# Expert-attention weights split once, kept in DRAM and reloaded for later batches; new bounds for the reciprocal safety test

A Trainium2 kernel in raw Bass, reviewed for correctness before it was run.

## The reference

~~~python
import numpy as np
import jax
import jax.numpy as jnp
def _softmax(x, axis=-1):
    return jax.nn.softmax(x, axis=axis)
def _gelu(x):
    return jax.nn.gelu(x, approximate=True)
def _silu(x):
    return jax.nn.silu(x)
def _sigmoid(x):
    return jax.nn.sigmoid(x)
def _layernorm(x, axis=-1, eps=1e-05):
    m = jnp.mean(x, axis=axis, keepdims=True)
    v = jnp.var(x, axis=axis, keepdims=True)
    return (x - m) / jnp.sqrt(v + eps)
def _scatter_add(tgt, idx, src, axis=0):
    return tgt.at[idx].add(src)
def _segment_sum(src, seg, n):
    return jax.ops.segment_sum(src, seg, n)
kernel_name = 'mk_seq_postln_d2_jaxref_r8_f1b02a'
def setup_inputs(seed: int=0):
    np.random.seed(seed)
    _w = jnp.asarray
    def _L0_attn_setup():
        import jax, jax.numpy as jnp
        import numpy as np
        NUM_HEADS = 16
        EMBED_DIM = 128
        def _linear_attention(x, Wq, bq, Wk, bk, Wv, bv, Wo, bo):
            B, S, D = x.shape
            H = NUM_HEADS
            hd = D // H
            v = (x @ Wv + bv).reshape(B, S, H, hd)
            q = (x @ Wq + bq).reshape(B, S, H, hd)
            k = (x @ Wk + bk).reshape(B, S, H, hd)
            q = jax.nn.elu(q) + 1.0
            k = jax.nn.elu(k) + 1.0
            qT = q.transpose(1, 0, 2, 3)
            kT = k.transpose(1, 0, 2, 3)
            vT = v.transpose(1, 0, 2, 3)
            s0 = jnp.zeros((B, H, hd, hd), dtype=x.dtype)
            z0 = jnp.zeros((B, H, hd), dtype=x.dtype)
            def step(carry, qkv):
                s, z = carry
                q_i, k_i, v_i = qkv
                s = s + jnp.einsum('bhd,bhm->bhdm', k_i, v_i)
                z = z + k_i
                qs = jnp.einsum('bhd,bhdm->bhm', q_i, s)
                qz = jnp.einsum('bhd,bhd->bh', q_i, z)[..., None]
                return ((s, z), qs / (qz + 1e-06))
            (_, _), values = jax.lax.scan(step, (s0, z0), (qT, kT, vT))
            values = values.transpose(1, 0, 2, 3).reshape(B, S, D)
            return values @ Wo + bo
        key = jax.random.key(seed)
        ks = jax.random.split(key, 6)
        B, S, D = (4, 256, EMBED_DIM)
        sc = 1.0 / np.sqrt(D)
        return {'x': jax.random.normal(ks[0], (B, S, D), dtype=jnp.float32), 'mask': jnp.ones((B, S), dtype=jnp.int32), 'Wq': jax.random.normal(ks[1], (D, D), dtype=jnp.float32) * sc, 'bq': jnp.zeros((D,), dtype=jnp.float32), 'Wk': jax.random.normal(ks[2], (D, D), dtype=jnp.float32) * sc, 'bk': jnp.zeros((D,), dtype=jnp.float32), 'Wv': jax.random.normal(ks[3], (D, D), dtype=jnp.float32) * sc, 'bv': jnp.zeros((D,), dtype=jnp.float32), 'Wo': jax.random.normal(ks[4], (D, D), dtype=jnp.float32) * sc, 'bo': jnp.zeros((D,), dtype=jnp.float32)}
    _L0_attn_in = _L0_attn_setup()
    def _L0_ffn_setup():
        import jax, jax.numpy as jnp
        import numpy as np
        B, T, DIM = (4, 128, 128)
        H, E, DH, K = (8, 5, 64, 3)
        def _topk_mask(s, k):
            idx = jax.lax.top_k(s, k)[1]
            return jnp.sum(jax.nn.one_hot(idx, s.shape[-1], dtype=s.dtype), axis=-2)
        key = jax.random.key(seed)
        ks = jax.random.split(key, 6)
        w = lambda k, shape: jax.random.normal(k, shape, jnp.float32) * 0.02
        return {'x': jax.random.normal(ks[0], (B, T, DIM), jnp.float32), 'Wq': w(ks[1], (DIM, H * E * DH)), 'Wkv': w(ks[2], (DIM, 2 * H * E * DH)), 'Ws': w(ks[3], (DIM, H * E)), 'Wd': w(ks[4], (DIM, H * E)), 'Wo': w(ks[5], (DH, E * DIM))}
    _L0_ffn_in = _L0_ffn_setup()
    def _L1_attn_setup():
        import jax, jax.numpy as jnp
        import numpy as np
        import math
        D_MODEL = 128
        N_HEADS = 16
        HEAD_DIM = D_MODEL // N_HEADS
        def rotary_embedding(dim, seq_len):
            inv_freq = 1.0 / 10000.0 ** (jnp.arange(0, dim, 2, dtype=jnp.float32) / dim)
            t = jnp.arange(seq_len, dtype=jnp.float32)
            freqs = t[:, None] * inv_freq[None, :]
            return jnp.concatenate((freqs, freqs), axis=-1)
        def apply_rope(x, rope):
            x1 = x[..., ::2]
            x2 = x[..., 1::2]
            ang = rope[..., ::2]
            c, s = (jnp.cos(ang), jnp.sin(ang))
            o1 = x1 * c - x2 * s
            o2 = x1 * s + x2 * c
            return jnp.stack((o1, o2), axis=-1).reshape(x.shape)
        key = jax.random.key(seed)
        ks = jax.random.split(key, 9)
        d = D_MODEL
        sc = 1.0 / math.sqrt(d)
        return {'x': jax.random.normal(ks[0], (2, 256, d), dtype=jnp.float32), 'Wq': jax.random.normal(ks[1], (d, d), dtype=jnp.float32) * sc, 'bq': jax.random.normal(ks[2], (d,), dtype=jnp.float32) * 0.02, 'Wk': jax.random.normal(ks[3], (d, d), dtype=jnp.float32) * sc, 'bk': jax.random.normal(ks[4], (d,), dtype=jnp.float32) * 0.02, 'Wv': jax.random.normal(ks[5], (d, d), dtype=jnp.float32) * sc, 'bv': jax.random.normal(ks[6], (d,), dtype=jnp.float32) * 0.02, 'Wo': jax.random.normal(ks[7], (d, d), dtype=jnp.float32) * sc, 'bo': jax.random.normal(ks[8], (d,), dtype=jnp.float32) * 0.02}
    _L1_attn_in = _L1_attn_setup()
    def _L1_ffn_setup():
        import jax, jax.numpy as jnp
        import numpy as np
        CAPACITY = 0.5
        key = jax.random.key(seed)
        ks = jax.random.split(key, 7)
        b, s, d, h = (4, 1024, 128, 512)
        sc_r = 1.0 / np.sqrt(d)
        sc_1 = 1.0 / np.sqrt(d)
        sc_2 = 1.0 / np.sqrt(h)
        return {'x': jax.random.normal(ks[0], (b, s, d), dtype=jnp.float32), 'w_r': jax.random.uniform(ks[1], (d, 1), jnp.float32, -sc_r, sc_r), 'b_r': jax.random.uniform(ks[2], (1,), jnp.float32, -sc_r, sc_r), 'W1': jax.random.uniform(ks[3], (d, h), jnp.float32, -sc_1, sc_1), 'b1': jax.random.uniform(ks[4], (h,), jnp.float32, -sc_1, sc_1), 'W2': jax.random.uniform(ks[5], (h, d), jnp.float32, -sc_2, sc_2), 'b2': jax.random.uniform(ks[6], (d,), jnp.float32, -sc_2, sc_2)}
    _L1_ffn_in = _L1_ffn_setup()
    _d = {'L0_attn_x': _L0_attn_in['x'], 'L0_attn_mask': _L0_attn_in['mask'], 'L0_attn_Wq': _L0_attn_in['Wq'], 'L0_attn_bq': _L0_attn_in['bq'], 'L0_attn_Wk': _L0_attn_in['Wk'], 'L0_attn_bk': _L0_attn_in['bk'], 'L0_attn_Wv': _L0_attn_in['Wv'], 'L0_attn_bv': _L0_attn_in['bv'], 'L0_attn_Wo': _L0_attn_in['Wo'], 'L0_attn_bo': _L0_attn_in['bo'], 'L0_ffn_Wq': _L0_ffn_in['Wq'], 'L0_ffn_Wkv': _L0_ffn_in['Wkv'], 'L0_ffn_Ws': _L0_ffn_in['Ws'], 'L0_ffn_Wd': _L0_ffn_in['Wd'], 'L0_ffn_Wo': _L0_ffn_in['Wo'], 'L1_attn_Wq': _L1_attn_in['Wq'], 'L1_attn_bq': _L1_attn_in['bq'], 'L1_attn_Wk': _L1_attn_in['Wk'], 'L1_attn_bk': _L1_attn_in['bk'], 'L1_attn_Wv': _L1_attn_in['Wv'], 'L1_attn_bv': _L1_attn_in['bv'], 'L1_attn_Wo': _L1_attn_in['Wo'], 'L1_attn_bo': _L1_attn_in['bo'], 'L1_ffn_w_r': _L1_ffn_in['w_r'], 'L1_ffn_b_r': _L1_ffn_in['b_r'], 'L1_ffn_W1': _L1_ffn_in['W1'], 'L1_ffn_b1': _L1_ffn_in['b1'], 'L1_ffn_W2': _L1_ffn_in['W2'], 'L1_ffn_b2': _L1_ffn_in['b2']}
    _x0 = _d['L0_attn_x']
    _d['L0_attn_x'] = jax.random.normal(jax.random.fold_in(jax.random.key(seed), 1), (4, 1024, 128), dtype=_x0.dtype)
    del _x0
    return _d
def reference(L0_attn_x, L0_attn_mask, L0_attn_Wq, L0_attn_bq, L0_attn_Wk, L0_attn_bk, L0_attn_Wv, L0_attn_bv, L0_attn_Wo, L0_attn_bo, L0_ffn_Wq, L0_ffn_Wkv, L0_ffn_Ws, L0_ffn_Wd, L0_ffn_Wo, L1_attn_Wq, L1_attn_bq, L1_attn_Wk, L1_attn_bk, L1_attn_Wv, L1_attn_bv, L1_attn_Wo, L1_attn_bo, L1_ffn_w_r, L1_ffn_b_r, L1_ffn_W1, L1_ffn_b1, L1_ffn_W2, L1_ffn_b2):
    def _L0_attn_ref(x, mask, Wq, bq, Wk, bk, Wv, bv, Wo, bo):
        import jax, jax.numpy as jnp
        import numpy as np
        NUM_HEADS = 16
        EMBED_DIM = 128
        def _linear_attention(x, Wq, bq, Wk, bk, Wv, bv, Wo, bo):
            B, S, D = x.shape
            H = NUM_HEADS
            hd = D // H
            v = (x @ Wv + bv).reshape(B, S, H, hd)
            q = (x @ Wq + bq).reshape(B, S, H, hd)
            k = (x @ Wk + bk).reshape(B, S, H, hd)
            q = jax.nn.elu(q) + 1.0
            k = jax.nn.elu(k) + 1.0
            qT = q.transpose(1, 0, 2, 3)
            kT = k.transpose(1, 0, 2, 3)
            vT = v.transpose(1, 0, 2, 3)
            s0 = jnp.zeros((B, H, hd, hd), dtype=x.dtype)
            z0 = jnp.zeros((B, H, hd), dtype=x.dtype)
            def step(carry, qkv):
                s, z = carry
                q_i, k_i, v_i = qkv
                s = s + jnp.einsum('bhd,bhm->bhdm', k_i, v_i)
                z = z + k_i
                qs = jnp.einsum('bhd,bhdm->bhm', q_i, s)
                qz = jnp.einsum('bhd,bhd->bh', q_i, z)[..., None]
                return ((s, z), qs / (qz + 1e-06))
            (_, _), values = jax.lax.scan(step, (s0, z0), (qT, kT, vT))
            values = values.transpose(1, 0, 2, 3).reshape(B, S, D)
            return values @ Wo + bo
        return _linear_attention(x, Wq, bq, Wk, bk, Wv, bv, Wo, bo)
    def _L0_ffn_ref(x, Wq, Wkv, Ws, Wd, Wo):
        import jax, jax.numpy as jnp
        import numpy as np
        B, T, DIM = (4, 128, 128)
        H, E, DH, K = (8, 5, 64, 3)
        def _topk_mask(s, k):
            idx = jax.lax.top_k(s, k)[1]
            return jnp.sum(jax.nn.one_hot(idx, s.shape[-1], dtype=s.dtype), axis=-2)
        b, t, _ = x.shape
        scale = DH ** (-0.5)
        ss = jax.nn.sigmoid(x @ Ws).reshape(b, t, H, E)
        sd = jax.nn.sigmoid(x @ Wd).reshape(b, t, H, E)
        ms = _topk_mask(ss, K)
        md = _topk_mask(sd, K)
        ss_g = ss * ms
        sd_g = sd * md
        q5 = (x @ Wq).reshape(b, t, H, E, DH)
        kv = (x @ Wkv).reshape(b, t, 2, H, E, DH)
        k5, v5 = (kv[:, :, 0], kv[:, :, 1])
        q = jnp.einsum('bthed,bthe->bhtd', q5, sd_g)
        k = jnp.einsum('bthed,bthe->bhtd', k5, ss_g)
        v = jnp.einsum('bthed,bthe->bhtd', v5, ss_g)
        attn = jax.nn.softmax(jnp.einsum('bhid,bhjd->bhij', q * scale, k), axis=-1)
        out = jnp.einsum('bhij,bhjd->bihd', attn, v)
        o5 = jnp.einsum('bthd,dm->bthm', out, Wo).reshape(b, t, H, E, DIM)
        return jnp.einsum('bthem,bthe->btm', o5, md)
    def _L1_attn_ref(x, Wq, bq, Wk, bk, Wv, bv, Wo, bo):
        import jax, jax.numpy as jnp
        import numpy as np
        import math
        D_MODEL = 128
        N_HEADS = 16
        HEAD_DIM = D_MODEL // N_HEADS
        def rotary_embedding(dim, seq_len):
            inv_freq = 1.0 / 10000.0 ** (jnp.arange(0, dim, 2, dtype=jnp.float32) / dim)
            t = jnp.arange(seq_len, dtype=jnp.float32)
            freqs = t[:, None] * inv_freq[None, :]
            return jnp.concatenate((freqs, freqs), axis=-1)
        def apply_rope(x, rope):
            x1 = x[..., ::2]
            x2 = x[..., 1::2]
            ang = rope[..., ::2]
            c, s = (jnp.cos(ang), jnp.sin(ang))
            o1 = x1 * c - x2 * s
            o2 = x1 * s + x2 * c
            return jnp.stack((o1, o2), axis=-1).reshape(x.shape)
        B, S, d = x.shape
        H, Dh = (N_HEADS, HEAD_DIM)
        q = (x @ Wq + bq).reshape(B, S, H, Dh).transpose(0, 2, 1, 3)
        k = (x @ Wk + bk).reshape(B, S, H, Dh).transpose(0, 2, 1, 3)
        v = (x @ Wv + bv).reshape(B, S, H, Dh).transpose(0, 2, 1, 3)
        rope = rotary_embedding(Dh, S)
        q = apply_rope(q, rope)
        k = apply_rope(k, rope)
        scores = jnp.einsum('bhqd,bhkd->bhqk', q, k) / math.sqrt(Dh)
        attn = jax.nn.softmax(scores, axis=-1)
        out = jnp.einsum('bhqk,bhkd->bhqd', attn, v)
        out = out.transpose(0, 2, 1, 3).reshape(B, S, d)
        return out @ Wo + bo
    def _L1_ffn_ref(x, w_r, b_r, W1, b1, W2, b2):
        import jax, jax.numpy as jnp
        import numpy as np
        CAPACITY = 0.5
        b, s, d = x.shape
        k = int(CAPACITY * s)
        weights = (jnp.einsum('bsd,do->bso', x, w_r) + b_r).squeeze(-1)
        top_vals, _ = jax.lax.top_k(weights, k)
        threshold = top_vals[:, -1]
        selected = weights > threshold[:, None]
        hidden = jax.nn.gelu(jnp.einsum('bsd,dh->bsh', x, W1) + b1, approximate=False)
        blk = jnp.einsum('bsh,hd->bsd', hidden, W2) + b2
        m = selected[..., None]
        return jnp.where(m, blk, x)
    x = L0_attn_x
    x = _layernorm(x + _L0_attn_ref(x, L0_attn_mask, L0_attn_Wq, L0_attn_bq, L0_attn_Wk, L0_attn_bk, L0_attn_Wv, L0_attn_bv, L0_attn_Wo, L0_attn_bo), axis=-1)
    x = _layernorm(x + _L0_ffn_ref(x, L0_ffn_Wq, L0_ffn_Wkv, L0_ffn_Ws, L0_ffn_Wd, L0_ffn_Wo), axis=-1)
    x = _layernorm(x + _L1_attn_ref(x, L1_attn_Wq, L1_attn_bq, L1_attn_Wk, L1_attn_bk, L1_attn_Wv, L1_attn_bv, L1_attn_Wo, L1_attn_bo), axis=-1)
    x = _layernorm(x + _L1_ffn_ref(x, L1_ffn_w_r, L1_ffn_b_r, L1_ffn_W1, L1_ffn_b1, L1_ffn_W2, L1_ffn_b2), axis=-1)
    return x
_drawn_inputs = setup_inputs
def setup_inputs(seed=0):
    import zlib
    import numpy as np
    out = dict(_drawn_inputs(seed))
    spreads = {'L0_attn_bq': (0.0, 2.0),
     'L0_attn_bk': (0.0, 2.0),
     'L0_attn_bv': (0.0, 0.1),
     'L0_attn_bo': (0.0, 0.1)}
    factors = {'L0_attn_Wq': 2.916,
     'L0_ffn_Wq': 39.509,
     'L0_ffn_Ws': 11.964,
     'L0_ffn_Wd': 9.933,
     'L1_attn_bq': 29.261,
     'L1_attn_bk': 24.505,
     'L1_attn_bo': 2.744,
     'L1_ffn_b1': 4.469,
     'L1_ffn_b2': 3.119}
    for name, (base, spread) in spreads.items():
        noise = np.random.default_rng([zlib.crc32(name.encode()), seed]).standard_normal(out[name].shape)
        drawn = base * np.exp(spread * noise) if base else spread * noise
        out[name] = jnp.asarray(drawn.astype(out[name].dtype))
    for name, factor in factors.items():
        out[name] = (out[name] * factor).astype(out[name].dtype)
    return out
~~~

## The kernel before

This version passed the check below.

Parts that the change does not touch are left out, as marked.

~~~python
import concourse.bass as bass
from concourse import mybir
from contextlib import ExitStack, nullcontext
F32 = mybir.dt.float32
F32R = mybir.dt.float32r
BF16 = mybir.dt.bfloat16
I32 = mybir.dt.int32
ALU = mybir.AluOpType
ACT = mybir.ActivationFunctionType
AX = mybir.AxisListType
P = 128
B, T, D = 4, 1024, 128
NT = T // P
HALF = 512
LN_EPS = 1e-5
H = 16
HD = D // H
ONE = 1
class Steps:
    def __init__(self, eng, sem, base=0):
        self.eng, self.sem, self.base, self.n = eng, sem, base, 0
    def done(self, ins):
# ... lines 23 to 48 left out
                                    ALU.mult, ALU.add))
    for _ in range(3):
        st.link(nc.vector.tensor_tensor(half_step, rs[:, :], rs[:, :], ALU.mult))
        st.link(nc.vector.scalar_tensor_tensor(half_step, half_step, -0.5, var, ALU.mult, ALU.mult))
        st.link(nc.vector.scalar_tensor_tensor(rs[:, :], half_step, 1.5, rs[:, :], ALU.add, ALU.mult))
        yield
    for half in range(2):
        for t in range(4 * half, 4 * half + 4):
            st.done(nc.vector.tensor_scalar(out[:, t, :], y[:, t, :], mv[:, t, 0:1], rs[:, t:t + 1],
                                            ALU.subtract, ALU.mult))
        yield
def layer_norm(nc, st, y, out, stats, mv, rs, tmp):
    st.settle()
    for _ in layer_norm_parts(nc, st, y, out, stats, mv, rs, tmp):
        pass
LN_PARTS = 8
LN_STEPS = 3 * NT + 3 + 9
class Signals:
    def __init__(self, nc):
        self.nc, self.held, self.handles = nc, ExitStack(), []
    def names(self, tag):
        def sem(name):
            self.handles.append(self.held.enter_context(self.nc.semaphore(tag + name)))
            return self.handles[-1]
        return sem
    def clear(self, eng):
        numbers = sorted(handle.num for handle in self.handles)
        first = 0
        for n in range(1, len(numbers) + 1):
            if n == len(numbers) or numbers[n] != numbers[n - 1] + 1:
                eng.sem_clear(range(numbers[first], numbers[n - 1] + 1))
                first = n
    def release(self):
        self.held.close()
class Programs:
    def sync(self, body):
        self.sync_body = body
    def gpsimd(self, body):
        self.gpsimd_body = body
    def scalar(self, body):
        self.scalar_body = body
    def tensor(self, body):
        self.tensor_body = body
    def vector(self, body):
        self.vector_body = body
SAFE_LOW, SAFE_HIGH = 1e-18, 1e18
def only_if(eng, flag):
    return eng.If(eng.value_load(flag[0:1, 2:3], min_val=0, max_val=1))
def safe_parts(nc, dve, judged, recips, ok, good):
    nc.vector.tensor_scalar(ok, recips, SAFE_LOW, None, ALU.is_ge).then_inc(judged, 1)
    yield
    dve.wait_ge(judged, 1)
    nc.vector.scalar_tensor_tensor(ok, recips, SAFE_HIGH, ok, ALU.is_le, ALU.mult).then_inc(judged, 1)
    yield
    dve.wait_ge(judged, 2)
    nc.vector.reduce_sum(good[:, 0:1], ok, AX.X).then_inc(judged, 1)
def turn_counts(nc, pe, judged, good, ident, row):
    pe.wait_ge(judged, 3)
    nc.tensor.matmul(row, good[:, 0:1], ident[:, :], start=True, stop=True).then_inc(judged, 1)
def raise_flag(nc, dve, judged, row, total, count, flag):
    dve.wait_ge(judged, 4)
    nc.vector.reduce_sum(total[0:1, 0:1], row, AX.X).then_inc(judged, 1)
    dve.wait_ge(judged, 5)
    nc.vector.tensor_scalar(flag, total[0:1, 0:1], float(count), None, ALU.is_lt).then_inc(judged, 1)
    dve.wait_ge(judged, 6)
class ExpertFront:
    NH, E, DH, TOP = 8, 5, 64, 3
    NG = 2 * NH
    HALF_W = 3 * DH // 2 * E
    GATE_STEPS = 2 + 4 + 2 * (E - 1) + 4 + 1 + 4
    HALVES = ((0, HALF), (HALF, T))
    def __init__(self, nc, ctx, signals, I, tag):
        NH, E, NG = self.NH, self.E, self.NG
        self.nc, self.I, self.tag = nc, I, tag
        held = lambda name, shape: ctx.enter_context(nc.sbuf_tensor(tag + name, shape, F32))
        self.picked, self.xT = held("picked", [P, 2, NT, NH * E]), held("xT", [P, T])
        self.base = self.end = nc.sbuf_base
        sb, sem = self.place, signals.names(tag)
        self.w = sb("w", [P, 2, 2, 2, self.HALF_W], F32R)
        self.raw_w = sb("raw_w", [P, 2, self.HALF_W])
        self.wg = sb("wg", [P, NG * E])
        self.xh, self.xl = sb("xh", [P, 2, T], F32R), sb("xl", [P, 2, T], F32R)
        self.gate = sb("gate", [P, NT, NG * E])
        self.g15 = sb("g15", [P, 2, NT, NH, 3, E])
        self.beats = sb("beats", [P, NT * NG, E, E], BF16)
        self.mask = sb("mask", [P, NT * NG, E])
        self.w_in, self.raw_in, self.w_high, self.w_low = map(sem, ("w_in", "raw_in", "w_high", "w_low"))
        self.clear, self.x_high, self.x_low, self.steps = map(sem, ("clear", "x_high", "x_low", "steps"))
    def place(self, name, shape, dt=F32):
        tensor = self.nc.alloc_sbuf_tensor_at(self.tag + name, shape, dt, offset=self.end)
        size = 2 if dt == BF16 else 4
        for n in shape[1:]:
            size *= n
        self.end += -(-size // 32) * 32
        return tensor.ap()
    def load_gates(self, sp):
        at = self.NH * self.E
        sp.dma_start(self.wg[:, 0:at], self.I["L0_ffn_Ws"]).then_inc(self.w_in, 16)
        sp.dma_start(self.wg[:, at:], self.I["L0_ffn_Wd"]).then_inc(self.w_in, 16)
    def load_weights(self, sp, n, h):
        if n:
            sp.wait_ge(self.w_low, n)
        sp.dma_start(self.raw_w[:, :, :], self.I["L0_ffn_W"][h]).then_inc(self.raw_in, 16)
    def high_weights(self, act, n, par):
        act.wait_ge(self.raw_in, 16 * (n + 1))
        self.nc.scalar.copy(self.w[:, par, 0, :, :], self.raw_w[:, :, :]).then_inc(self.w_high, 1)
    def low_weights(self, pool, n, par):
        pool.wait_ge(self.w_high, n + 1)
        self.nc.gpsimd.tensor_tensor(self.w[:, par, 1, :, :], self.raw_w[:, :, :], self.w[:, par, 0, :, :].bitcast(F32), ALU.subtract).then_inc(self.w_low, 1)
    def zero_beats(self):
        self.nc.gpsimd.memset(self.beats[:, :, :, :], 0.0).then_inc(self.clear, 1)
    def exps(self, r, bank):
        return self.nc.scalar.activation(self.gate[:, 4 * r:4 * r + 4, :], bank[:, 0:4 * self.NG * self.E].rearrange("p (t c) -> p t c", t=4), ACT.Exp, scale=-1.0)
    def split_high(self, b):
        for lo, hi in self.HALVES:
            self.nc.scalar.copy(self.xh[:, b % 2, lo:hi], self.xT[:, lo:hi]).then_inc(self.x_high, 1)
    def split_low(self, dve, b):
        for r, (lo, hi) in enumerate(self.HALVES):
            dve.wait_ge(self.x_high, 2 * b + r + 1)
            self.nc.vector.tensor_tensor(self.xl[:, b % 2, lo:hi], self.xT[:, lo:hi], self.xh[:, b % 2, lo:hi].bitcast(F32), ALU.subtract).then_inc(self.x_low, 1)
    def gate_parts(self, dve, b, shares_done=None):
        nc, gate, beats, mask, picked = self.nc, self.gate, self.beats, self.mask, self.picked
        NH, E, NG, DH = self.NH, self.E, self.NG, self.DH
        st = Steps(dve, self.steps, self.GATE_STEPS * b)
        gb = gate[:, :, :]
        st.done(nc.vector.tensor_scalar(gb, gb, 1.0, None, ALU.add))
        yield
        st.settle_apart()
        for t in range(0, NT, 2):
            st.done(nc.vector.reciprocal(gb[:, t:t + 2, :], gb[:, t:t + 2, :]))
            yield
        st.settle()
        g = gb.rearrange("p t (g e) -> p (t g) e", e=E)
        for e in range(E):
            for lo, hi, op in ((0, e, ALU.is_ge), (e + 1, E, ALU.is_gt)):
                if lo < hi:
                    st.done(nc.vector.tensor_tensor(beats[:, :, e, lo:hi], g[:, :, lo:hi], g[:, :, e:e + 1].broadcast_to([P, NT * NG, hi - lo]), op))
                    yield
        st.settle()
        for c in range(0, NT * NG, NT * NG // 4):
            some = slice(c, c + NT * NG // 4)
            st.done(nc.vector.reduce_sum(mask[:, some, :], beats[:, some, :, :], AX.X))
            yield
        st.settle()
        st.done(nc.vector.tensor_scalar(mask[:, :, :], mask[:, :, :], float(self.TOP), None, ALU.is_lt))
        yield
        st.settle()
        m = mask[:, :, :].rearrange("p (t s g) e -> p t s (g e)", t=NT, s=2)
        if shares_done is not None:
            dve.wait_ge(*shares_done)
        st.done(nc.vector.tensor_copy(picked[:, b % 2, :, :], m[:, :, 1, :]))
# ... lines 200 to 209 left out
def linear_into(nc, x_dram, out, ps, ident, I, place, signals, front):
    ctx = ExitStack()
    with ctx:
        sb = lambda name, shape, dt=F32: ctx.enter_context(nc.sbuf_tensor("a_" + name, shape, dt))
        sem = signals.names("a_")
        NJ = HD + 1
        SPENT = 4 * (4 * T + (B - 1) * NT * D)
# ... lines 217 to 240 left out
        MOMENT_STEPS, NEWTON_STEPS = 2 * NT + 2, 14
        FRONT = [("turn_x", 0), ("turn_x", 1), ("q", 0), ("k", 0), ("q", 1), ("k", 1)]
# ... lines 243 to 270 left out
        def _(sp):
# ... lines 272 to 289 left out
            for n in range(2):
                front.load_weights(sp, n, n)
        @block.gpsimd
        def _(pool):
# ... lines 294 to 579 left out
def switch_attention(nc, x, kept, ps, ident, I, place, signals, past, front, lead, recips, with_max, tag):
    NH, E, DH, TOP = 8, 5, 64, 3
    ED = E * DH
    U = 2 * NT
    HD2 = DH // 2
    HALF_W = 3 * HD2 * E
    NG = 2 * NH
    HALVES = ((0, HALF), (HALF, T))
    SPLIT = ((0, 0), (1, 0), (0, 1))
    ctx = ExitStack()
    with ctx:
        sb = lambda name, shape, dt=F32: ctx.enter_context(nc.sbuf_tensor(tag + name, shape, dt))
# ... lines 592 to 597 left out
        w, wg, xh, xl, g15, picked, xT = front.w, front.wg, front.xh, front.xl, front.g15, front.picked, front.xT
        gated = sb("gated", [P, 2, 2, HALF_W])
        assert lead is None or lead.needs <= nc.sbuf_base
        tok = sb("tok", [P, 4, 3, NT, DH])
# ... lines 602 to 619 left out
        if with_max:
            mx, neg_max = sb("mx", [P, NT]), sb("neg_max", [1, T])
            max_ps, max_rdy, neg_ps, neg_rdy = map(sem, ("max_ps", "max", "neg_ps", "neg"))
        w_in, w_low, clear, x_low, steps = front.w_in, front.w_low, front.clear, front.x_low, front.steps
        wo_in, x_kept = sem("wo_in"), sem("x_kept")
        xT_ps, xT_sb, gate_ps, gate_exp = map(sem, ("xT_ps", "xT_sb", "gate_ps", "gate_exp"))
        proj_ps, mult, tok_rdy = map(sem, ("proj_ps", "mult", "tok_rdy"))
        turn_ps, high_rdy, k_low, q_low = map(sem, ("turn_ps", "high", "k_low", "q_low"))
        swapped = [sem("swapped0"), sem("swapped1")]
# ... lines 629 to 642 left out
        SHARES = NT * E
        MOMENT_STEPS, NEWTON_STEPS = 2 * NT + 2, 14
        GATE_STEPS = front.GATE_STEPS
        OUT_STEPS = 10
        Z_COPIES = 8
        WAYS = len(proj_b)
# ... lines 649 to 653 left out
        def run_periods(eng, period):
            def batch(b, first, last):
                for h in range(NH):
                    period(b * NH + h, b, h, h % 2,
                           before=(b - 1, NH - 1) if h == 0 else (b, h - 1),
                           ahead=(h + 2) % NH,
                           start=first and h == 0,
                           has_next=not (last and h == NH - 1),
                           projecting=not (last and h >= NH - 2),
                           splitting=not (last and h + 3 >= NH),
                           slots=slots_of(b, h, first, last),
                           norm_last=not first,
                           gates_next=not last)
            batches(eng, batch)
        def lead_pieces(n, p):
            return () if lead is None else lead.AT.get((n - (B * NH - 2), p), ())
        def last_z(half):
            return probs[:, 2 * half:2 * half + 2, :].rearrange("p a n -> p (a n)")[:, 0:3 * HALF].rearrange("p (k n) -> p k n", k=3)
        def last_y(half):
            return psum[:, half, 0:HALF]
        SLOTS = ("2A", "2B", "3A", "3B")
        def slots_of(b, h, first, last):
            if h == 0 and not last:
                return {slot: ("prepare", b + 1, k) for k, slot in enumerate(SLOTS)}
            if 1 <= h <= 3 and not first:
                return {slot: ("out", b - 1, k) for slot, k in zip(SLOTS, range(4 * (h - 1), min(4 * h, OUT_STEPS)))}
            return {}
        def copies_before(b, k):
            return Z_COPIES * b + k - k // 5
        block = ctx.enter_context(place)
        @block.sync
        def _(sp):
            if kept is not None:
                sp.dma_start(kept[:, :, :], x[:, :, :]).then_inc(x_kept, 16)
            if not ready:
                front.load_gates(sp)
                for n in range(2):
                    front.load_weights(sp, n, n)
            for e in range(E):
                at = DH * (e % 2)
                sp.dma_start(wo[at:at + DH, e // 2, :], I["L0_ffn_Wo"][:, e * D:(e + 1) * D]).then_inc(wo_in, 16)
            front.load_weights(sp, 2, 2)
            def swap_keys(n):
                sp.wait_ge(k_low, n + 1)
                for at in (0, DH):
                    other = DH - at
                    sp.dma_start(kk[at:at + DH, n % 2, :, 1, :].bitcast(F32), kk[other:other + DH, n % 2, :, 0, :].bitcast(F32)).then_inc(swapped[n % 2], 16)
            def batch(b, first, last):
                for h in range(NH):
                    if not (last and h + 3 >= NH):
                        front.load_weights(sp, b * NH + h + 3, (h + 3) % NH)
                    if not (last and h == NH - 1):
                        swap_keys(b * NH + h + 1)
            swap_keys(0)
            batches(sp, batch)
            if lead is not None:
                sp.wait_ge(proj_ps, U * B * NH)
                sp.wait_ge(tok_rdy, TOK0 + NT * B * NH)
                lead.load(sp)
                lead.lay_first(sp)
        @block.gpsimd
        def _(pool):
            if past is not None:
                past.clear(pool)
            pool.sem_inc(psum_rdy, PSUM0)
            for half in range(2):
                pool.sem_inc(z_rdy[half], Z0)
            nc.gpsimd.memset(ones[:, :], 1.0).then_inc(clear, 1)
            if not ready:
                front.zero_beats()
            def add_probs(n, par, i):
                pool.wait_ge(exp_rdy, EXP0 + NT * n + i + 1)
                if i == 1:
                    pool.wait_ge(sum_ps, SUM0 + n - 1)
                    prev = probs[:, 0, :]
                else:
                    pool.wait_ge(psum_rdy, PSUM0 + (NT - 1) * n + i - 1)
                    prev = psum[:, par, :]
                nc.gpsimd.tensor_tensor(psum[:, par, :], prev, probs[:, i % 4, :], ALU.add).then_inc(psum_rdy, 1)
            def add_share(half, n, b, h):
                pool.wait_ge(share_rdy, SHARE0 + SHARES * n + SHARES // 2 * (half + 1))
                if h == 0:
                    pool.sem_inc(z_rdy[half], 1)
                    return
                pool.wait_ge(z_rdy[half], Z0 + n)
                some = slice(half * (NT // 2), (half + 1) * (NT // 2))
                zf, sf = (a.rearrange("p t e d -> p (t e d)") for a in (z[b % 2][:, some, :, :], share[:, some, :, :]))
                nc.gpsimd.tensor_tensor(zf, zf, sf, ALU.add).then_inc(z_rdy[half], 1)
            def period(n, b, h, par, before, ahead, start, has_next, projecting, splitting, slots, norm_last, gates_next):
                for i in range(1, NT):
                    add_probs(n, par, i)
                    if i == 3 and norm_last and h == 6:
                        inverse_roots(b - 1)
                    if i == 1 and n >= 2:
                        add_share(1, n - 2, *((b, h - 2) if h >= 2 else (b - 1, NH - 2 + h)))
                    if i == 5 and splitting:
                        front.low_weights(pool, n + 3, 1 - par)
                    if i == 7 and not start:
                        add_share(0, n - 1, *before)
            def inverse_roots(b):
                pool.wait_ge(moments, MOMENT_STEPS * (b + 1))
                st = Steps(pool, newton, NEWTON_STEPS * b)
                var, half_step = tmp[:, 0, :], tmp[:, 1, :]
                for _ in range(3):
                    st.link(nc.gpsimd.tensor_tensor(half_step, rs[:, :], rs[:, :], ALU.mult))
                    st.link(nc.gpsimd.tensor_tensor(half_step, half_step, var, ALU.mult))
                    st.link(nc.gpsimd.tensor_scalar(half_step, half_step, -0.5, 1.5, ALU.mult, ALU.add))
                    st.link(nc.gpsimd.tensor_tensor(rs[:, :], half_step, rs[:, :], ALU.mult))
                st.link(nc.gpsimd.tensor_tensor(shift[:, :], mv[:, :, 0], rs[:, :], ALU.mult))
                st.done(nc.gpsimd.tensor_scalar(shift[:, :], shift[:, :], -1.0, None, ALU.mult))
                assert st.n == NEWTON_STEPS, st.n
            for n in range(2 if ready else 0, 3):
                front.low_weights(pool, n, n % 2)
            run_periods(pool, period)
            add_share(1, B * NH - 2, B - 1, NH - 2)
            if lead is not None:
                pool.wait_ge(proj_ps, U * B * NH)
                pool.wait_ge(tok_rdy, TOK0 + NT * B * NH)
                lead.values(pool)
                pool.wait_ge(pv_done, PV0 + NT * B * NH)
        @block.scalar
        def _(act):
            nc.scalar.preload_act_table(ACT.Exp)
            act.sem_inc(exp_rdy, EXP0)
            act.sem_inc(acc_sb, ACC0)
            act.sem_inc(share_rdy, SHARE0)
            def high_weights(n, par):
                if not (isinstance(n, int) and n < 2):
                    act.wait_ge(proj_ps, U * (n - 1))
                front.high_weights(act, n, par)
            def turned_x(b, r):
                act.wait_ge(xT_ps, 2 * b + r + 1)
                if r == 0 and not (isinstance(b, int) and b == 0):
                    act.wait_ge(x_low, 2 * b)
                    act.wait_ge(normed, NT * max(b - 2, 0))
                lo, hi = HALVES[r]
                nc.scalar.copy(xT[:, lo:hi], turn_b).then_inc(xT_sb, 1)
            def gate_exps(b, r):
                act.wait_ge(gate_ps, 2 * b + r + 1)
                if not (isinstance(b, int) and b == 0):
                    act.wait_ge(steps, GATE_STEPS * b)
                front.exps(r, turn_b).then_inc(gate_exp, 1)
            def split_x(b):
                act.wait_ge(xT_sb, 2 * b + 2)
                if b >= 2:
                    act.wait_ge(proj_ps, U * NH * (b - 1))
                front.split_high(b)
            def copy_keys(n, par):
# ... lines 802 to 830 left out
                    nc.scalar.activation(out[:, b * NT + t, :], y[:, t, :], ACT.Identity, bias=shift[:, t:t + 1], scale=rs[:, t:t + 1]).then_inc(normed, 1)
            def copy_out(b, k):
                if k % 5 == 4:
                    return
                act.wait_ge(zT_ps, ZT0 + OUT_STEPS * b + k + 1)
                if k % 5 == 3:
                    nc.scalar.copy(yT, turn_b).then_inc(zT_sb, 1)
                else:
                    n_rows = min(P, ED - k % 5 * P)
                    nc.scalar.copy(zT[0:n_rows, k % 5, :], turn_b[0:n_rows, :]).then_inc(zT_sb, 1)
            def probabilities(n, i):
                act.wait_ge(score_ps, NT * n + i + 1)
                act.wait_ge(pv_done, PV0 + NT * n + i - 3)
                act.wait_ge(psum_rdy, PSUM0 + (NT - 1) * n + (max(i - 4, 1) if i >= 4 else i - 3))
                nc.scalar.activation(probs[:, i % 4, :], score_b[i % 2], ACT.Exp).then_inc(exp_rdy, 1)
            def copy_slot(slots, name):
                if name in slots:
                    kind, b, k = slots[name]
                    if kind == "out":
                        copy_out(b, k)
                    elif k < 2:
                        turned_x(b, k)
                    else:
                        gate_exps(b, k - 2)
            def period(n, b, h, par, before, ahead, start, has_next, projecting, splitting, slots, norm_last, gates_next):
                for p in range(NT // 2):
                    if p == 0 and has_next:
                        copy_keys(n + 1, 1 - par)
                    if p >= 2:
                        copy_slot(slots, f"{p}A")
                    for i in (2 * p, 2 * p + 1):
                        probabilities(n, i)
                        if p >= 2 and i % 2:
                            copy_slot(slots, f"{p}B")
                        if p >= 2 and not start:
                            gated_share(n - 1, *before, (2 * i - 8, 2 * i - 7))
                    if p == 0 and not start:
                        copy_acc(n - 1)
                        copy_sums(n - 1)
                    if p == 0 and has_next:
                        copy_queries(n + 1, 1 - par)
                    if p == 0 and h == 1 and gates_next:
                        split_x(b + 1)
                    if p == 1 and h == 7 and norm_last:
                        finish_norm(b - 1)
                    if p == 1 and splitting:
                        high_weights(n + 3, 1 - par)
            if ready:
                act.sem_inc(xT_sb, 2)
                act.sem_inc(gate_exp, 2)
            else:
                for r in range(2):
                    turned_x(0, r)
                for r in range(2):
                    gate_exps(0, r)
                split_x(0)
                for n in range(2):
                    high_weights(n, n)
            high_weights(2, 0)
            copy_keys(0, 0)
            copy_queries(0, 0)
            run_periods(act, period)
            last_n = B * NH - 1
            copy_acc(last_n)
            copy_sums(last_n)
            for k in range(6 if lead is None else 0):
                act.wait_ge(zT_ps, ZT0 + OUT_STEPS * (B - 1) + k + 1)
                n_rows = min(P, ED - k % 3 * P)
                nc.scalar.copy(last_z(k // 3)[0:n_rows, k % 3, :], last_b[k][0:n_rows, :]).then_inc(zT_sb, 1)
            for half in range(2 if lead is None else 0):
                act.wait_ge(zT_ps, ZT0 + OUT_STEPS * (B - 1) + 7 + half)
                nc.scalar.copy(last_y(half), last_b[6 + half]).then_inc(zT_sb, 1)
        @block.tensor
        def _(pe):
            pe.sem_inc(pv_done, PV0)
            pe.sem_inc(sum_ps, SUM0)
            pe.sem_inc(sumT_ps, SUMT0)
            pe.sem_inc(accT_ps, ACCT0)
            pe.sem_inc(zT_ps, ZT0)
            def prepare(b, k):
                r = k % 2
                if k == 2:
                    pe.wait_ge(xT_sb, 2 * b + 2)
                    pe.wait_ge(w_in, 16 * 2)
                for j in range(4):
                    t = 4 * r + j
                    if k < 2:
                        last = nc.tensor.transpose(turn_b[:, j * P:(j + 1) * P], x[:, b * NT + t, :], ident[:, :])
                    else:
                        last = nc.tensor.matmul(turn_b[:, j * NG * E:(j + 1) * NG * E], xT[:, t * P:(t + 1) * P], wg[:, :], start=True, stop=True)
                last.then_inc(xT_ps if k < 2 else gate_ps, 1)
            def prepared(b, k):
                pe.wait_ge(xT_sb if k < 2 else gate_exp, 2 * b + k % 2 + 1)
            def project(n, par, t, x_of, new_x):
                if t == 0:
                    pe.wait_ge(w_low, n + 1)
                if t % 4 == 0 and new_x:
                    pe.wait_ge(x_low, 2 * x_of + t // 4 + 1)
                for j in range(2):
                    u = 2 * t + j
                    pe.wait_ge(mult, MULT0 + max(U * n + u - WAYS + 1, 0))
                    if t == 2 and j == 1 and n >= 3:
                        pe.wait_ge(sum_sb, n - 2)
                    if u % WAYS >= 2 and n >= 2:
                        pe.wait_ge(exp_rdy, EXP0 + NT * (n - 2) + t - 1)
                    for i, (a, part) in enumerate(((xh, 0), (xl, 0), (xh, 1))):
                        last = nc.tensor.matmul(proj_b[u % WAYS][:, 0:HALF_W], a[:, x_of % 2, t * P:(t + 1) * P], w[:, par, part, j, :], start=(i == 0), stop=(i == 2))
                    last.then_inc(proj_ps, 1)
            def turn_keys(n):
                pe.wait_ge(tok_rdy, TOK0 + NT * (n + 1))
                pe.wait_ge(q_low, n)
                pe.wait_ge(o_rdy, O0 + max(n - 2, 0))
                turn(n, 1)
            def turn_queries(n):
                pe.wait_ge(k_low, n + 1)
                turn(n, 0)
            def turn(n, j):
                for p in range(NT // 2):
                    last = nc.tensor.transpose(turn_b[:, p * P:(p + 1) * P], tok[:, n % 4, j, 2 * p:2 * p + 2, :].rearrange("p a d -> p (a d)"), ident[:, :])
                last.then_inc(turn_ps, 1)
            def scores(n, par, i, has_next):
                if i == 0:
                    pe.wait_ge(q_low, n + 1)
                    pe.wait_ge(swapped[par], 32 * (n // 2 + 1))
                if i % 2 or i == 0 and with_max:
                    pe.wait_ge(mult, MULT0 + min(U * (n + 2) + 4 * (i // 2 + 1), U * B * NH))
                if i == 0:
                    if with_max:
                        query_max(n, par, has_next)
                pe.wait_ge(exp_rdy, EXP0 + NT * n + i - 1)
                for c, (k_part, q_part) in enumerate(SPLIT):
                    for side, (lo, hi) in enumerate(HALVES):
                        rows = slice(DH * side, DH * side + DH)
                        last = nc.tensor.matmul(score_b[i % 2][:, lo:hi], kk[rows, par, k_part, (side + i) % 2, i // 2 * P:(i // 2 + 1) * P], qq[rows, par, q_part, :],
                                                start=(c == 0), stop=(c == 2 and not with_max))
                if with_max:
                    for lo, hi in HALVES:
                        last = nc.tensor.matmul(score_b[i % 2][:, lo:hi], ones[0:1, :], neg_max[:, lo:hi], start=False, stop=True)
                last.then_inc(score_ps, 1)
            def query_max(n, par, has_next):
                pe.wait_ge(exp_rdy, EXP0 + NT * n)
# ... lines 972 to 1051 left out
            def slots_left(n, b, h):
                if h == 1 and b < B - 1:
                    prepared(b + 1, 3)
                if 2 <= h <= 4 and b > 0:
                    out_left(b - 1, min(4 * (h - 1), OUT_STEPS))
            def period(n, b, h, par, before, ahead, start, has_next, projecting, splitting, slots, norm_last, gates_next):
                for p in range(NT // 2):
                    steps = (2 * p, 2 * p + 1)
# ... lines 1060 to 1137 left out
        def _(dve):
# ... lines 1139 to 1144 left out
            def gate_part(n, b, h, t, j):
                if j == 0:
                    dve.wait_ge(tok_rdy, TOK0 + NT * n + t - 1)
                u = 2 * t + j
                dve.wait_ge(proj_ps, U * n + u + 1)
                g = g15[:, b % 2, t, h, :, :]
                shape = lambda a: a.rearrange("p (j d e) -> p j d e", j=3, e=E)
                nc.vector.tensor_tensor(shape(gated[:, t % 2, j, :]), shape(proj_b[u % WAYS][:, 0:HALF_W]),
                                        g.unsqueeze(2).broadcast_to([P, 3, HD2, E]), ALU.mult).then_inc(mult, 1)
            def low_keys(n):
# ... lines 1155 to 1222 left out
            def max_rows(n):
# ... lines 1224 to 1226 left out
                for half, (lo, hi) in enumerate(HALVES):
                    dve.wait_ge(neg_ps, 2 * n + half + 1)
                    nc.vector.tensor_scalar(neg_max[:, lo:hi], turn_b[0:1, :], -1.0, None, ALU.mult).then_inc(neg_rdy, 1)
            def period(n, b, h, par, before, ahead, start, has_next, projecting, splitting, slots, norm_last, gates_next):
                if gates_next and h == 1:
                    waiting["gates"] = gate_parts(b + 1)
# ... lines 1233 to 1293 left out
def rotary_attention(nc, x, out, ps, ident, I, place, signals, tag):
    G = 4
    NG = H // G
    STEPS = G // 2 * NT
    BS = NG * STEPS
    NP = H // 2
    Z_PIECES = [(kind, half) for half in range(2) for kind in ("turn_out", "project_out")]
    X_PIECES = ([("turn_x", 0), ("turn_x", 1)] + [(kind, half) for kinds in (("q", "q_sw"), ("k", "k_sw")) for half in range(2) for kind in kinds]
                + [("v", 0), ("v", 1)])
    NZ, NX = len(Z_PIECES), len(X_PIECES)
    TURN = 4
    Z_AT, NORM_AT, X_AT = 5, 9, 14
    with_max = True
    ctx = ExitStack()
    with ctx:
        sb = lambda name, shape, dt=F32: ctx.enter_context(nc.sbuf_tensor(tag + name, shape, dt))
# ... lines 1310 to 1341 left out
        W_IN = 16 * 10
        SC, VC = 2 * STEPS, STEPS
        NORM_STEPS = LN_STEPS + 1
        ROPE_STEPS = 2 * 2 * 5
        DMAS = 1 + G
        heads_dram = nc.dram_tensor(tag + "heads", [B, 2, H, 4, HD, T], F32).ap()
# ... lines 1348 to 1652 left out
class ExpertTail:
    PIECES = [("turn", half, c) for half in range(2) for c in range(3)]
    PIECES = PIECES[0:3] + [("project", 0, None)] + PIECES[3:6] + [("project", 1, None)]
# ... lines 1656 to 1687 left out
class RotaryLead:
    G = 4
    PIECES = ([("turn_x", 0), ("turn_x", 1)] + [(kind, half) for kinds in (("q", "q_sw"), ("k", "k_sw")) for half in range(2) for kind in kinds]
              + [("v", 0), ("v", 1)])
    AT = {(0, 1): (0, 1), (0, 2): (2, 3), (0, 3): (4, 5), (1, 0): (6, 7), (1, 1): (8, 9), (1, 2): (10, 11)}
    ROPE_STEPS = 2 * 2 * 5
    COUNTS = B * 8 * NT
    def __init__(self, nc, signals, x, ps, ident, I, tag):
# ... lines 1696 to 1716 left out
        self.heads = nc.dram_tensor(tag + "heads", [B, 2, H, 4, HD, T], F32).ap()
# ... lines 1718 to 1721 left out
    def place(self, name, shape, dt=F32):
# ... lines 1723 to 1726 left out
        self.end += -(-size // 32) * 32
        return tensor.ap()
    def load(self, sp):
        sp.sem_inc(self.laid_out, ONE)
# ... lines 1731 to 1749 left out
    def lay_out(self, sp, b, groups, laid, js=(0, 1)):
        G = self.G
# ... lines 1752 to 1816 left out
def rotary_led(nc, x, ps, ident, place, signals, lead, tail, ahead, recips, flag, tag):
    G = 4
    NG = H // G
    STEPS = G // 2 * NT
    BS = NG * STEPS
    NP = H // 2
    Z_PIECES = [(kind, half) for half in range(2) for kind in ("turn_out", "project_out")]
    X_PIECES = lead.PIECES
    NZ, NX, NE = len(Z_PIECES), len(X_PIECES), len(tail.PIECES)
    TURN = 3
    NORM_AT = 14
    NU = 3
    PIECE_STEPS = [i for i in range(5, STEPS * NG, 2) if i % NT != TURN][:NE + NX]
    TAIL_NORM = 30
    ctx = ExitStack()
    with ctx:
# ... lines 1833 to 1853 left out
        SC = 2 * STEPS
        NORM_STEPS = LN_STEPS + 1
        ROPE_STEPS = lead.ROPE_STEPS
        DMAS = 2
# ... lines 1858 to 2114 left out
def depth_lead(nc, x, out_dram, ps, ident, I, place, signals, past, weights, kept_from, spared, tag):
    FF = 512
    NB = FF // P
    K = T // 2
    ctx = ExitStack()
    with ctx:
        sb = lambda name, shape, dt=F32: ctx.enter_context(nc.sbuf_tensor(tag + name, shape, dt))
# ... lines 2122 to 2143 left out
        MOMENT_STEPS, NEWTON_STEPS = 2 * NT + 2, 14
# ... lines 2145 to 2385 left out
def redo_all(nc, r1, kept, out_dram, ps, ident, I, pasts, flag):
# ... lines 2387 to 2392 left out
    with nc.sbuf_tensor("redo_recips", [P, RotaryLead.COUNTS], F32) as recips:
        switch_attention(nc, r1, None, ps, ident, I, nullcontext(expert), signals, None, None, None, recips, True, "b_redo_")
    held = ExitStack()
    with held:
        r3 = held.enter_context(nc.sbuf_tensor("redo_r3", [P, B * NT, D], F32))
        rotary_attention(nc, r1, r3, ps, ident, I, nullcontext(rotary), signals, "c_redo_")
        weights = DepthWeights(lambda name, shape: held.enter_context(nc.sbuf_tensor("d_redo_" + name, shape, F32)), sem)
# ... lines 2400 to 2468 left out
def program(nc, I, out_dram):
    ctx = ExitStack()
    with ctx:
        ps = ctx.enter_context(nc.psum_tensor("banks", [P, 8, HALF], F32))
        ident = ctx.enter_context(nc.sbuf_tensor("ident", [P, P], F32))
        flag = ctx.enter_context(nc.sbuf_tensor("flag", [1, 4], I32))
        r1 = ctx.enter_context(nc.sbuf_tensor("r1", [P, B * NT, D], F32))
        kept = nc.dram_tensor("r1_kept", [P, B * NT, D], F32).ap()
        linear, middle, depth = (Signals(nc) for _ in range(3))
        with ExitStack() as held:
            recips = held.enter_context(nc.sbuf_tensor("recips", [P, RotaryLead.COUNTS + B * H * NT], F32))
# ... lines 2480 to 2542 left out
_NAMES = ("L0_attn_x", "L0_attn_Wq", "L0_attn_bq", "L0_attn_Wk", "L0_attn_bk", "L0_attn_Wv", "L0_attn_bv",
# ... lines 2544 to 2547 left out
def kernel(**inputs):
# ... lines 2549 to 2563 left out
    for name, value in given.items():
        a = _np.ascontiguousarray(value)
        arrays[f"in_{name}"] = a
        aps[name] = nc.dram_tensor(f"in_{name}", a.shape, _mybir.dt.from_np(a.dtype), kind="ExternalInput").ap()
    out = nc.dram_tensor("out", (B, T, D), F32, kind="ExternalOutput").ap()
# ... lines 2569 to 2572 left out
~~~

## The change

The high and low float32r parts of each head's expert weights are the same in every batch, so they are computed only in the first batch. After each split the sync queue stores both parts to the DRAM tensor `split_w`. From the ninth period on they are loaded straight back into the two-slot `w` buffer, which frees the Scalar engine and GpSimd of that repeated work. The safe range for the reciprocals is also moved, so that the guarded recomputation path runs and must produce the output.

~~~diff
--- before.py
+++ after.py
@@ -90,9 +90,9 @@
     def tensor(self, body):
         self.tensor_body = body
     def vector(self, body):
         self.vector_body = body
-SAFE_LOW, SAFE_HIGH = 1e-18, 1e18
+SAFE_LOW, SAFE_HIGH = 1e18, 1e19
 def only_if(eng, flag):
     return eng.If(eng.value_load(flag[0:1, 2:3], min_val=0, max_val=1))
 def safe_parts(nc, dve, judged, recips, ok, good):
     nc.vector.tensor_scalar(ok, recips, SAFE_LOW, None, ALU.is_ge).then_inc(judged, 1)
@@ -132,8 +132,10 @@
         self.g15 = sb("g15", [P, 2, NT, NH, 3, E])
         self.beats = sb("beats", [P, NT * NG, E, E], BF16)
         self.mask = sb("mask", [P, NT * NG, E])
         self.w_in, self.raw_in, self.w_high, self.w_low = map(sem, ("w_in", "raw_in", "w_high", "w_low"))
+        self.w_kept, self.w_back = ([sem(f"{name}{par}") for par in range(2)] for name in ("w_kept", "w_back"))
+        self.split_w = nc.dram_tensor(tag + "split_w", [NH, P, 2, 2, self.HALF_W], F32).ap()
         self.clear, self.x_high, self.x_low, self.steps = map(sem, ("clear", "x_high", "x_low", "steps"))
     def place(self, name, shape, dt=F32):
         tensor = self.nc.alloc_sbuf_tensor_at(self.tag + name, shape, dt, offset=self.end)
         size = 2 if dt == BF16 else 4
@@ -148,10 +150,25 @@
     def load_weights(self, sp, n, h):
         if n:
             sp.wait_ge(self.w_low, n)
         sp.dma_start(self.raw_w[:, :, :], self.I["L0_ffn_W"][h]).then_inc(self.raw_in, 16)
+    def keep_weights(self, sp, n):
+        sp.wait_ge(self.w_low, n + 1)
+        sp.dma_start(self.split_w[n], self.w[:, n % 2, :, :, :].bitcast(F32)).then_inc(self.w_kept[n % 2], 16)
+    def reload_weights(self, sp, n):
+        if n == self.NH:
+            for par in range(2):
+                sp.wait_ge(self.w_kept[par], 16 * self.NH // 2)
+        sp.dma_start(self.w[:, n % 2, :, :, :].bitcast(F32), self.split_w[n % self.NH]).then_inc(self.w_back[n % 2], 16)
+    def weights_ready(self, pe, n):
+        if n < self.NH:
+            pe.wait_ge(self.w_low, n + 1)
+        else:
+            pe.wait_ge(self.w_back[n % 2], 16 * ((n - self.NH) // 2 + 1))
     def high_weights(self, act, n, par):
         act.wait_ge(self.raw_in, 16 * (n + 1))
+        if n >= 2:
+            act.wait_ge(self.w_kept[par], 16 * (n // 2))
         self.nc.scalar.copy(self.w[:, par, 0, :, :], self.raw_w[:, :, :]).then_inc(self.w_high, 1)
     def low_weights(self, pool, n, par):
         pool.wait_ge(self.w_high, n + 1)
         self.nc.gpsimd.tensor_tensor(self.w[:, par, 1, :, :], self.raw_w[:, :, :], self.w[:, par, 0, :, :].bitcast(F32), ALU.subtract).then_inc(self.w_low, 1)
@@ -699,12 +716,20 @@
                     other = DH - at
                     sp.dma_start(kk[at:at + DH, n % 2, :, 1, :].bitcast(F32), kk[other:other + DH, n % 2, :, 0, :].bitcast(F32)).then_inc(swapped[n % 2], 16)
             def batch(b, first, last):
                 for h in range(NH):
-                    if not (last and h + 3 >= NH):
-                        front.load_weights(sp, b * NH + h + 3, (h + 3) % NH)
+                    n = b * NH + h
+                    if n + 3 < NH:
+                        front.load_weights(sp, n + 3, n + 3)
+                    elif n + 3 < B * NH:
+                        sp.wait_ge(proj_ps, U * (n + 2))
+                        front.reload_weights(sp, n + 3)
+                    if n + 2 < NH:
+                        front.keep_weights(sp, n + 2)
                     if not (last and h == NH - 1):
                         swap_keys(b * NH + h + 1)
+            for n in range(2):
+                front.keep_weights(sp, n)
             swap_keys(0)
             batches(sp, batch)
             if lead is not None:
                 sp.wait_ge(proj_ps, U * B * NH)
@@ -745,9 +770,9 @@
                     if i == 3 and norm_last and h == 6:
                         inverse_roots(b - 1)
                     if i == 1 and n >= 2:
                         add_share(1, n - 2, *((b, h - 2) if h >= 2 else (b - 1, NH - 2 + h)))
-                    if i == 5 and splitting:
+                    if i == 5 and n + 3 < NH:
                         front.low_weights(pool, n + 3, 1 - par)
                     if i == 7 and not start:
                         add_share(0, n - 1, *before)
             def inverse_roots(b):
@@ -872,9 +897,9 @@
                     if p == 0 and h == 1 and gates_next:
                         split_x(b + 1)
                     if p == 1 and h == 7 and norm_last:
                         finish_norm(b - 1)
-                    if p == 1 and splitting:
+                    if p == 1 and n + 3 < NH:
                         high_weights(n + 3, 1 - par)
             if ready:
                 act.sem_inc(xT_sb, 2)
                 act.sem_inc(gate_exp, 2)
@@ -922,9 +947,9 @@
             def prepared(b, k):
                 pe.wait_ge(xT_sb if k < 2 else gate_exp, 2 * b + k % 2 + 1)
             def project(n, par, t, x_of, new_x):
                 if t == 0:
-                    pe.wait_ge(w_low, n + 1)
+                    front.weights_ready(pe, n)
                 if t % 4 == 0 and new_x:
                     pe.wait_ge(x_low, 2 * x_of + t // 4 + 1)
                 for j in range(2):
                     u = 2 * t + j
~~~

## The check

The check is the build for the chip, then a run in the instruction-level simulator with its race detector on. The run must end, and the outputs must be finite and agree with the reference within bounds. The ways it can end:

A. it passes
B. a data race: two accesses to the same memory (SBUF, PSUM or DRAM) that nothing orders, a PSUM bank conflict among them
C. a semaphore race: a wait that different increments can meet, or an increment or clear that is not ordered with a wait and can change what the wait sees
D. deadlock or hang: instructions wait on each other for ever, whether the build finds the cycle, the simulator stops, or the run times out
E. NaN or inf turns up in an output or on the way
F. wrong values: finite, but they differ from the reference by more than the check allows
G. a read of memory that was never written or still holds another tile's data, or an access out of bounds
H. the build refuses the kernel: no space, an operand or instruction that the hardware rules do not allow, or a check of the builder such as low-precision accumulation
I. the chip stops the program with an error

## The review, before the run

Sizes: `B = 4`, `NH = 8`, so periods n run 0..31. `U = 2 * NT = 16`. `w` has two slots by parity and `raw_w` has one.

**First-batch splitting.** `load_weights(n)` waits `w_low >= n`, so `raw_w` is overwritten only after the previous low split has read it. `high_weights(n)` for n >= 2 overwrites slot n%2 after `proj_ps >= U * (n - 1)` and `w_kept[par] >= 16 * (n // 2)`. For n = 7 that is 48, met by keeps 1, 3 and 5, all issued by period 3. `low_weights` follows through `w_high`. Safe.

**Semaphore sharing.** Keeps of one parity cannot overlap, because keep n+2 needs `w_low >= n + 3`, which lies behind the Scalar engine's wait on keep n. `w_back` is split by parity as well. Reload n+2 waits for projection n, which itself waited for reload n. No wait is ambiguous.

**Reload against PE.** Period n reloads n+3 into the slot of n+1 after `sp.wait_ge(proj_ps, U * (n + 2))`, which covers projection n+1. `weights_ready` wants `16 * ((n - NH) // 2 + 1)`: 16 for n = 8 and 9, 32 for n = 10 and 11. The counts match.

**DRAM ordering.** `split_w` is read only after both `w_kept` semaphores reach `16 * self.NH // 2` = 64, which means four keeps per parity. As a data condition this is right. The Trainium skill's page "DMA: Bandwidth & Descriptors" states that one queue does not order two DMAs, so a completion wait is needed.

**SP program order: the least trusted place.** Keeps 0 and 1 are issued before `swap_keys(0)`. In the loop, period n issues keep n+2, but only after the load or reload branch:

- n = 3: `load_weights(6)`, keep 5, `swap_keys(4)`.
- n = 4: `load_weights(7)`, keep 6, `swap_keys(5)`.
- n = 5: n+3 = 8 is not below `NH`, so the `elif` runs. It waits `proj_ps >= 112`, then calls `reload_weights(sp, 8)`. Its `if n == self.NH` branch waits for `w_kept[0] >= 64` and `w_kept[1] >= 64`.

At that point keeps 0, 2, 4 and 6 bring `w_kept[0]` to 64. For odd parity only keeps 1, 3 and 5 have been issued, so `w_kept[1]` stops at 48. The missing 16 come from keep 7. That keep is issued by `if n + 2 < NH: front.keep_weights(sp, n + 2)` in the same period 5, below the reload. SP executes in order, so it waits for a DMA that it has not yet issued. No other engine increments `w_kept`.

The stop then spreads. `swap_keys(6)` sits behind the blocked wait. PE in `scores` for n = 6 needs `swapped[0] >= 32 * (6 // 2 + 1)` = 128 and has 96. The Scalar engine then waits on `score_ps`, and GpSimd on `exp_rdy`. The main pass stops in its first batch, and the redo pass has the same order. Issuing keep 7 before reload 8 would cure it, since `w_low >= 8` is reached in period 4.

**Bounds.** With `SAFE_LOW, SAFE_HIGH = 1e18, 1e19` almost no reciprocal counts as safe, so the flag rises and the recomputation runs. That would be slower yet still correct, but the main pass never gets that far.

**Build.** Four more semaphores per `ExpertFront` and one DRAM tensor per tag are small additions. The total semaphore use is not visible. The DMAs use `.bitcast(F32)` on both transfers, as the key swap already does. The `n + 3 < NH` guards replace `splitting` alike on the Scalar engine and GpSimd.

Chances: A 2%, B 2%, C 1%, D 91%, E 0.5%, F 1%, G 0.5%, H 2%, I 0%.

Forecast: D

## The result

The version deadlocked.

~~~text
DeadlockException: Deadlock detected!
simulate(): machine quiescent with 8 timeline(s) still parked — deadlock:
  core 0 I-1603: parked on SemWait { wait: SyncWait { sync_type: semaphore, id: 105, ant_name: Some("b_w_kept1"), wait_mode: sem_ge_imm, wait_value: Some(64), wait_reg: None }, receive_overhead_ns: 0 }
  core 0 I-17863: parked on SemWait { wait: SyncWait { sync_type: semaphore, id: 156, ant_name: Some("b_proj_ps"), wait_mode: sem_ge_imm, wait_value: Some(129), wait_reg: None }, receive_overhead_ns: 7 }
  core 0 I-17865: parked on DeviceAcquire { device: Engine { engine: DVE, component: WAIT_STAGE }, role: OTHER, parts: DeviceParts { mask: 65535, mode: 0 } }
  core 0 I-17867: parked on DeviceAcquire { device: Engine { engine: DVE, component: WAIT_STAGE }, role: OTHER, parts: DeviceParts { mask: 65535, mode: 0 } }
  core 0 I-2040: parked on SemWait { wait: SyncWait { sync_type: semaphore, id: 166, ant_name: Some("b_exp"), wait_mode: sem_ge_imm, wait_value: Some(52), wait_reg: None }, receive_overhead_ns: 8 }
  core 0 I-3551: parked on SemWait { wait: SyncWait { sync_type: semaphore, id: 159, ant_name: Some("b_turn_ps"), wait_mode: sem_ge_imm, wait_value: Some(15), wait_reg: None }, receive_overhead_ns: 8 }
  core 0 I-3554: parked on DeviceAcquire { device: Engine { engine: Activation, component: WAIT_STAGE }, role: OTHER, parts: DeviceParts { mask: 65535, mode: 0 } }
  core 0 I-8555: parked on SemWait { wait: SyncWait { sync_type: semaphore, id: 106, ant_name: Some("b_w_back0"), wait_mode: sem_ge_imm, wait_value: Some(16), wait_reg: None }, receive_overhead_ns: 12 }
  Core 0: SP waits for an instruction of its own.
  The program has branches, so an instruction said to be still to come may never run.
  Core 0: SP is stuck at I-1603 (DMACopy, kernel.py:161): b_w_kept1 (Sem105) is 48 and must be >= 64. SP I-1605 (DMACopy, kernel.py:156) would add 16, but comes 1 instruction after this wait, on the same engine.
  Core 0: DVE is stuck at I-17863 (TensorTensor, kernel.py:1177): b_proj_ps (Sem156) is 128 and must be >= 129. PE I-8558 (Matmult, kernel.py:962) would add 1, but comes 3 instructions after I-8555, where PE is stuck; 383 more instructions would add to it.
  Core 0: PL is stuck at I-2040 (EventSemaphore, just before kernel.py:757): b_exp (Sem166) is 50 and must be >= 52. ACT I-3555 (Activation, kernel.py:870) would add 1, but comes 2 instructions after I-3551, where ACT is stuck; 207 more instructions would add to it.
[cut]
~~~

## The repair

A later version passed the same check. Against the failing version:

~~~diff
--- before.py
+++ after.py
@@ -714,23 +714,23 @@
                 sp.wait_ge(k_low, n + 1)
                 for at in (0, DH):
                     other = DH - at
                     sp.dma_start(kk[at:at + DH, n % 2, :, 1, :].bitcast(F32), kk[other:other + DH, n % 2, :, 0, :].bitcast(F32)).then_inc(swapped[n % 2], 16)
             def batch(b, first, last):
                 for h in range(NH):
                     n = b * NH + h
                     if n + 3 < NH:
                         front.load_weights(sp, n + 3, n + 3)
-                    elif n + 3 < B * NH:
+                    if n + 2 < NH:
+                        front.keep_weights(sp, n + 2)
+                    if NH <= n + 3 < B * NH:
                         sp.wait_ge(proj_ps, U * (n + 2))
                         front.reload_weights(sp, n + 3)
-                    if n + 2 < NH:
-                        front.keep_weights(sp, n + 2)
                     if not (last and h == NH - 1):
                         swap_keys(b * NH + h + 1)
             for n in range(2):
                 front.keep_weights(sp, n)
             swap_keys(0)
             batches(sp, batch)
             if lead is not None:
                 sp.wait_ge(proj_ps, U * B * NH)
                 sp.wait_ge(tok_rdy, TOK0 + NT * B * NH)
~~~

## Why

**The fault.** On the sync queue, the wait for all kept weights stands in program order before the last store that satisfies it. The lines are in the `batch` loop:

- first, `elif n + 3 < B * NH:` with `front.reload_weights(sp, n + 3)`;
- after it, `if n + 2 < NH:` with `front.keep_weights(sp, n + 2)`.

Reload 8 is the one with `if n == self.NH:`, and it demands `sp.wait_ge(self.w_kept[par], 16 * self.NH // 2)`, which is 64 for each parity. Reload 8 is issued when n + 3 = 8, so in period 5. Keep 7 is issued when n + 2 = 7, also in period 5, but below it.

**The arithmetic.** Keeps 0 and 1 come before the loop, and periods 0 to 4 issue keeps 2 to 6. Even parity then has keeps 0, 2, 4 and 6, which make 64. Odd parity has keeps 1, 3 and 5, which make 48.

SP passes `proj_ps >= 112` and the even wait, then stops at the odd one. The tool reports `b_w_kept1 (Sem105) is 48 and must be >= 64`, and that SP I-1605 `would add 16, but comes 1 instruction after this wait, on the same engine`. `keep_weights` is the only code that increments `w_kept`, so no other engine can free SP.

**How the rest stops.**

- Reload 8 never starts, so PE waits for `b_w_back0` >= 16. That is `weights_ready(pe, 8)`: 16 * ((8 - 8) // 2 + 1) = 16.
- `b_proj_ps` is 128, which is 16 * 8, so projections 0 to 7 are complete. DVE wants 129, which is `U * n + u + 1` for n = 8, u = 0.
- ACT wants `b_turn_ps` >= 15. With two turns per period, keys before queries, 15 is the keys of n = 7.
- GpSimd wants `b_exp` 52 and sees 50. That fits the first `add_probs` of period 6 if `EXP0` is 2.

All of these come after the SP stop and are consequences of it.

**The repair.** It moves `front.keep_weights(sp, n + 2)` above the reload and replaces `elif` by `if NH <= n + 3 < B * NH:`. The new condition selects the same trips as the old `elif`. The only trip whose order changes is period 5, where keep and reload both occur.

Keep 7 needs `w_low >= 8`. GpSimd raises that in period 4, from a split that needs `w_kept[1] >= 48`, and 48 is reached without keep 7. So nothing it needs is issued by SP later than keep 7.

The repair is a cure. No wait is removed or lowered, and all eight keeps are still complete before the first read of `split_w`.

**Not involved.** The `SAFE_LOW, SAFE_HIGH` bounds stay as they are in the version that passed. So do the semaphores per parity, the `n + 3 < NH` guards on ACT and GpSimd, and `weights_ready`.

**Not settled.** The stop is in the semaphores tagged `b_`. The recomputation pass was never reached; since it uses the same SP loop, it would be expected to stop in the same way (not run). The value of `EXP0` is inferred. The report does not say where in PE's period projection 8 stands relative to the scores of period 6. Since SP had not issued `swap_keys(6)`, PE must have met projection 8 first.

## On a chip

It would hang on a chip too: SP runs its own stream in order, and the wait for 64 stands before the only DMA that can raise the semaphore from 48. This rests on the code and on the Trainium skill's page "Debugging Trainium Hangs", which names unsatisfiable semaphore waits as a cause of hangs at kernel level. A run on a chip was not made.

## The review in hindsight

The review was right, and the deciding step was to unroll the SP loop at the period where the branch changes. It listed which keeps had been issued at n = 5 and compared them with the demand: "`w_kept[1]` stops at 48. The missing 16 come from keep 7." The tool printed the same two numbers, and the proposed cure, keep 7 before reload 8, is the repair that passed.

One part of its account of the spread does not match the report. It said "PE in `scores` for n = 6 needs `swapped[0] >= 32 * (6 // 2 + 1)` = 128 and has 96" and "The Scalar engine then waits on `score_ps`". The counts for `swapped[0]` hold, but PE stopped before that wait: the report has PE at `b_w_back0` >= 16, the missing reload 8 itself, and ACT at `b_turn_ps` >= 15.

The review took `swap_keys(6)` as the first thing PE would miss and did not weigh that period 6 also projects n + 2 = 8, for which `weights_ready` needs that reload. For ACT, the visible order `copy_keys(n + 1, 1 - par)` before `probabilities(n, i)` offered an earlier place to stop. Neither slip touches the cause.

## What to carry to other kernels

When a loop both produces a counter and waits for its full total on one in-order queue, write out the trip where the code switches from producing to consuming, and check that the last increment is issued above the wait. Here the stores run at n + 2 and the reloads at n + 3, so the last store and the first reload meet in the same trip, and the order of the two `if` blocks decided whether the wait could end; with a reload look-ahead larger still, the wait would stand in an earlier trip and reordering within a trip would not help. A right total is not enough: list which increments have been issued by that line, for each parity.
